# A change to a kernel

A Trainium2 kernel in raw Bass. Each change is traced through the code before it is run; then its result is given, and at the end why.

## The inputs

From the reference program:

~~~python
kernel_name = 'mk_prb_d1_jaxref_r8_e23d6b'
~~~

The reference program's inputs, by name, type and shape:

~~~text
L0_attn_x: float32 [16, 256, 128]
L0_attn_w_q: float32 [128, 128]
L0_attn_s_q: float32 []
L0_attn_b_q: float32 [128]
L0_attn_w_k: float32 [128, 128]
L0_attn_s_k: float32 []
L0_attn_b_k: float32 [128]
L0_attn_w_v: float32 [128, 128]
L0_attn_s_v: float32 []
L0_attn_b_v: float32 [128]
L0_attn_w_o: float32 [128, 128]
L0_attn_s_o: float32 []
L0_attn_b_o: float32 [128]
L0_ffn_k0: bool [256, 512]
L0_ffn_k1: bool [512, 512]
L0_ffn_k2: bool [512, 128]
L0_ffn_s0: float32 []
L0_ffn_s1: float32 []
L0_ffn_s2: float32 []
~~~

## The kernel

This version passes the check below. Parts that the changes do not touch are left out, as marked.

~~~python
import itertools
from contextlib import ExitStack
import concourse.bass as bass
from concourse import mybir
BATCH, SEQ, HID = 16, 256, 128
HEADS, DH = 16, 8
HALF = HEADS // 2
PAIRS = HEADS // 2
FEAT = 512
P = 128
TT = SEQ // P
FB = FEAT // P
QPARTS, KPARTS = 3, 2
ROWS = DH * QPARTS * KPARTS
MROWS = ROWS + QPARTS
TILE = P // 2
COLS = HALF * SEQ
HROWS = QPARTS * HALF
GROUP = 4
GROUPS = HEADS // GROUP
VC = 32
TURN = 32
EPS = 1e-5
EXP_SCALE = float(DH) ** -0.5
X_UP = 2.0 ** 12
W0_DOWN = 2.0 ** -4
W1_DOWN = 2.0 ** -9
XN_MOST = 11.32
K_UP = 2.0 ** 14
FFN_SCALE = 2.0 * 2.0 * 2.0 / (X_UP * W0_DOWN * W1_DOWN)
EXP_LAG = 8
PE_AT = {"maxT0": 5, "maxT1": 9, "o": 22, "q": -10, "l2": -1, "k": -9, "l1_3": -3, "l1_0": -7, "l0a": -10,
         "ctx1": 16, "ctx2": 16, "ctx0": 12, "v": 1, "l1_1": -5, "l1_2": -6, "xT": -13, "l0b": -9}
ACT_AT = {"q_mid": -7, "q": -10, "max0": 5, "v": 1, "ffn": -1, "r1a": -5, "max1": 8, "xT": -13, "r0b": -9,
          "r1b": -3, "r0a": -10, "k": -9}
DVE_AT = {"r0a": -9, "meanvar": -20, "r1b": -2, "r1a": -4, "stats": -22, "turned1": 17, "turned2": 17, "r0b": -8,
          "outs": 22, "back": 20, "rden": 19, "turned0": 13}
POOL_AT = {"q_lo": -6, "k_lo": -8, "split0": 4, "split1": 7, "q_rest": -7, "xT_lo": -11, "norm": -18,
           "xres": -12, "ctxn": 19, "y": 3}
SP_AT = {"rows": -3, "max0": 7, "k_store": -5, "q_store": -4, "x": -24, "out": 24, "max1": 11}
FFN_WORK = ("l0a", "l0b", "l1_0", "l1_1", "l1_2", "l1_3", "l2", "r0a", "r0b", "r1a", "r1b", "ffn", "y")
FFN_LATER = {0: -7, 1: -1, BATCH - 2: 8, BATCH - 1: 8}
INPUT_WORK = ("norm", "xT", "xT_lo")
INPUT_LATER = {1: -22}
LAST_LATER = {"ctx0": 1, "ctx2": 4, "v": 2, "maxT1": -1, "l1_1": -1, "l1_2": 4, "l1_3": 2, "r1b": 2, "l2": 4, "ffn": 4}
LAST_WORK = ("ctx2", "turned2")
FIRST_SLOT = -40
END_SLOT = BATCH * PAIRS + 30
L1_BLOCKS = ("l1_0", "l1_1", "l1_2", "l1_3")
BANK = {"l0a": 0, "l1_0": 0, "maxT0": 0, "maxT1": 1, "xT": 1, "o": 1, "l0b": 1, "v": 1, "k": 2, "l1_2": 2,
        "l2": 3, "q": 3, "ctx0": 3, "ctx1": 3, "ctx2": 2}
def slot_of(table, work, b):
    later = FFN_LATER if work in FFN_WORK else INPUT_LATER if work in INPUT_WORK else {}
    last = LAST_LATER.get(work, 0) if b == BATCH - 1 else 0
    return PAIRS * b + table[work] + later.get(b, 0) + last
def stands(work, b):
    return b == BATCH - 1 or work not in LAST_WORK
def due(table, s):
    return [(work, b) for work in table for b in range(BATCH) if stands(work, b) and slot_of(table, work, b) == s]
def pair_in(s):
    return [divmod(s, PAIRS)] if 0 <= s < PAIRS * BATCH else []
def at_least(eng, sem, v):
    if v > 0:
        eng.wait_ge(sem, v)
def build(nc, x, w4, bqkv, bo, sc7, k0, k1, k2, out):
    f32, bf16, f16, u8 = mybir.dt.float32, mybir.dt.bfloat16, mybir.dt.float16, mybir.dt.uint8
    ALU, ACT, AX = mybir.AluOpType, mybir.ActivationFunctionType, mybir.AxisListType
    q_scratch = nc.dram_tensor("q_scratch", (2, QPARTS, 2 * DH, HALF, SEQ), bf16, kind="Internal").ap()
    k_scratch = nc.dram_tensor("k_scratch", (2, KPARTS, 2 * DH, HALF, SEQ), f16, kind="Internal").ap()
    with ExitStack() as ctx:
        def sb(name, shape, dt):
            return ctx.enter_context(nc.sbuf_tensor(name, shape, dt))
        def sem(name):
            return ctx.enter_context(nc.semaphore(name))
        w_sb = sb("w_sb", [P, 4, HID], f32)
        bqkv_sb = sb("bqkv_sb", [P, 3], f32)
        bo_sb = sb("bo_sb", [P, HID], f32)
# ... lines 78 to 80 left out
        k0_sb = sb("k0_sb", [P, 2, FEAT], u8)
        k1_sb = sb("k1_sb", [P, FB, FEAT], u8)
        k2_sb = sb("k2_sb", [P, FB, HID], u8)
        w0d = sb("w0d", [P, FEAT], f16)
        w0 = sb("w0", [P, FEAT], f16)
        w1 = sb("w1", [P, FB, FEAT], f16)
# ... lines 87 to 100 left out
        stats = sb("stats", [P, TT, 6], f32)
        meanvar = sb("meanvar", [P, TT, 2], f32)
# ... lines 103 to 108 left out
        xres = [sb(f"xres{n}", [P, TT, HID], f32) for n in range(3)]
        xT = [sb(f"xT{n}", [P, SEQ], f32) for n in range(2)]
        xT_hi = [sb(f"xT_hi{n}", [P, SEQ], f16) for n in range(3)]
        xT_lo = [sb(f"xT_lo{n}", [P, SEQ], f16) for n in range(3)]
# ... lines 113 to 123 left out
        r0_hi = sb("r0_hi", [P, FB, SEQ], f16)
        r0_lo = sb("r0_lo", [P, FB, SEQ], f16)
        r1_hi = sb("r1_hi", [P, FB, SEQ], f16)
        r1_lo = sb("r1_lo", [P, FB, SEQ], f16)
        ffn = [sb(f"ffn{n}", [P, TT, HID], f32) for n in range(2)]
# ... lines 129 to 133 left out
        ctxn = sb("ctxn", [P, SEQ // TURN, GROUPS, DH], f32)
        ctxT = sb("ctxT", [P, SEQ], f32)
        outs = [sb(f"outs{n}", [P, TT, HID], f32) for n in range(2)]
        max_pair = ctx.enter_context(nc.psum_tensor("max_pair", [P, 4 * SEQ], f32))
        exp_pair = ctx.enter_context(nc.psum_tensor("exp_pair", [P, 4 * SEQ], f32))
        work = [ctx.enter_context(nc.psum_tensor(f"work{n}", [P, 2 * SEQ], f32)) for n in range(4)]
        def max_banks(b, p):
            return exp_pair if b == 0 and p % 2 else max_pair
        def exp_banks(b, p):
            return max_pair if b == BATCH - 1 and p % 2 else exp_pair
        def psum(name):
            return work[BANK[name]]
        attn_weights_loaded = sem("attn_weights_loaded")
# ... lines 147 to 170 left out
        w0_ready = sem("w0_ready")
        w1_ready = sem("w1_ready")
# ... lines 173 to 181 left out
        xT_psum = sem("xT_psum")
        xT_copied = sem("xT_copied")
        xT_split = sem("xT_split")
        q_psum = sem("q_psum")
        k_psum = sem("k_psum")
        q_scaled = sem("q_scaled")
        k_scaled = sem("k_scaled")
# ... lines 189 to 192 left out
        q_mid_ready = sem("q_mid_ready")
        q_lo_ready = sem("q_lo_ready")
        max_psum = sem("max_psum")
        max_ready = sem("max_ready")
        max_split_step = sem("max_split_step")
        max_part_zeroed = sem("max_part_zeroed")
        max_parts_ready = sem("max_parts_ready")
        maxT_psum = sem("maxT_psum")
        max_rows_ready = sem("max_rows_ready")
        v_psum = sem("v_psum")
        v_ready = sem("v_ready")
        l0_psum = sem("l0_psum")
        r0_hi_ready = sem("r0_hi_ready")
        r0_ready = sem("r0_ready")
        l1_psum = sem("l1_psum")
        r1_hi_ready = sem("r1_hi_ready")
        r1_ready = sem("r1_ready")
        l2_psum = sem("l2_psum")
        ffn_ready = sem("ffn_ready")
        y_ready = sem("y_ready")
        exp_psum = sem("exp_psum")
        probs_ready = sem("probs_ready")
        ctx_psum = sem("ctx_psum")
        ctx_turned = sem("ctx_turned")
        rden_ready = sem("rden_ready")
        ctxn_ready = sem("ctxn_ready")
        ctxT_ready = sem("ctxT_ready")
        o_psum = sem("o_psum")
        out_ready = sem("out_ready")
        N_ATTN_DMAS = 3
        N_FFN_DMAS = 3
        LOADS = 16 * 2 * 2 * KPARTS
        MAX_LOADS = 16 * 2
        block = ctx.enter_context(nc.Block())
        def part_rows(par, part):
            first = par * TILE + part * DH * QPARTS
            return slice(first, first + DH * QPARTS)
        def store_q(eng, b):
            at_least(eng, rows_loaded[(b - 2) % 3], LOADS * ((b - 2) // 3 + 1) if b >= 2 else 0)
            eng.wait_ge(q_hi_ready, b + 1)
            eng.wait_ge(q_mid_ready, b + 1)
            eng.wait_ge(q_lo_ready, b + 1)
            eng.dma_start(q_scratch[b % 2].rearrange("r d e t -> (d e) r t"), q_part[:, :, :]
                          ).then_inc(q_stored[b % 2], 16)
        def store_k(eng, b):
            at_least(eng, rows_loaded[(b - 2) % 3], LOADS * ((b - 2) // 3 + 1) if b >= 2 else 0)
            eng.wait_ge(k_hi_ready, b + 1)
            eng.wait_ge(k_lo_ready, b + 1)
            eng.dma_start(k_scratch[b % 2].rearrange("r d e t -> (d e) r t"), k_part[:, :, :]
                          ).then_inc(k_stored[b % 2], 16)
        def load_k(eng, b):
            eng.wait_ge(k_stored[b % 2], 16 * (b // 2 + 1))
            at_least(eng, exp_psum, PAIRS * (b - 2))
            for par, part in itertools.product(range(2), range(KPARTS)):
                src = k_scratch[b % 2, part, par * DH:(par + 1) * DH].rearrange("d e t -> d (e t)")
                eng.dma_start(k_rows[b % 3][part_rows(par, part), :],
                              src.unsqueeze(1).to_broadcast([DH, QPARTS, COLS])).then_inc(rows_loaded[b % 3], 16)
        def load_q(eng, b):
            eng.wait_ge(q_stored[b % 2], 16 * (b // 2 + 1))
            at_least(eng, exp_psum, PAIRS * (b - 2))
            for par, part in itertools.product(range(2), range(KPARTS)):
                src = q_scratch[b % 2, :, par * DH:(par + 1) * DH].rearrange("r d e t -> d r (e t)")
                eng.dma_start(q_rows[b % 3][part_rows(par, part), :], src).then_inc(rows_loaded[b % 3], 16)
        @block.sync
        def _(sp):
            def load_x(b):
                at_least(sp, xn_ready, b - 1)
                at_least(sp, xres_ready, b - 1)
                sp.dma_start(xin[b % 2][:, :, :], x[b:b + 1, :, :].rearrange("a (t p) c -> p (a t) c", p=P)
                             ).then_inc(x_loaded[b % 2], 16)
            def store_max(b, half):
                sp.wait_ge(max_rows_ready, 2 * b + half + 1)
                for par in range(2):
                    sp.dma_start(q_rows[b % 3][par * TILE + ROWS:par * TILE + MROWS,
                                               half * COLS // 2:(half + 1) * COLS // 2],
                                 max_rows[half][par * HROWS:(par + 1) * HROWS, :]).then_inc(max_rows_loaded[half], 16)
            def store_out(b):
                sp.wait_ge(out_ready, b + 1)
                sp.dma_start(out[b:b + 1, :, :].rearrange("a (t p) c -> p (a t) c", p=P),
                             outs[b % 2][:, :, :]).then_inc(out_stored[b % 2], 16)
            def load_weights():
                u32 = mybir.dt.uint32
                for dst, src, loaded in (
                        (w_sb[:, :, :], w4, attn_weights_loaded),
                        (sc_sb[:, :], sc7.to_broadcast([P, 7]), attn_weights_loaded),
                        (bqkv_sb[:, :], bqkv, attn_weights_loaded),
                        (k0_sb[:, :, :].bitcast(u32), k0.rearrange("(a p) f -> p a f", p=P), ffn_weights_loaded),
                        (k1_sb[:, :, :].bitcast(u32), k1.rearrange("(a p) f -> p a f", p=P), ffn_weights_loaded),
                        (k2_sb[:, :, :].bitcast(u32), k2.rearrange("(a p) f -> p a f", p=P), ffn_weights_loaded),
                        (bo_sb[:, :], bo.to_broadcast([P, HID]), bo_loaded)):
                    sp.dma_start(dst, src).then_inc(loaded, 16)
            load_x(0)
            load_weights()
            load_x(1)
            store_k(sp, 0)
            store_q(sp, 0)
            load_q(sp, 0)
            sp.wait_ge(ones_ready, 3)
            for n in range(3):
                for par in range(2):
                    sp.dma_start(k_rows[n][par * TILE + ROWS:par * TILE + MROWS, :],
                                 ones[:, :].rearrange("r (x t) -> r x t", x=1).to_broadcast([QPARTS, HALF, SEQ])
                                 ).then_inc(ones_loaded, 16)
            for s in range(FIRST_SLOT, END_SLOT):
                for job, b in due(SP_AT, s):
                    if job == "max0":
                        store_max(b, 0)
                    elif job == "max1":
                        store_max(b, 1)
                    elif job == "q_store" and b > 0:
                        store_q(sp, b)
                    elif job == "k_store" and b > 0:
                        store_k(sp, b)
                    elif job == "rows" and b > 0:
                        load_k(sp, b)
                        load_q(sp, b)
                    elif job == "x" and b > 1:
                        load_x(b)
                    elif job == "out":
                        store_out(b)
            for n in range(2):
                sp.wait_ge(out_stored[n], 16 * BATCH // 2)
        def split_xT(engine, eng, b):
            eng.wait_ge(xT_copied, 2 * b + 2)
            at_least(eng, l0_psum, 2 * (b - 2))
            engine.tensor_tensor(xT_lo[b % 3][:, :], xT[b % 2][:, :], xT_hi[b % 3][:, :], ALU.subtract
                                 ).then_inc(xT_split, 1)
        def split_k(engine, eng, b):
            eng.wait_ge(k_hi_ready, b + 1)
            engine.tensor_tensor(k_part[:, 1, :], qk[:, 1, :], k_part[:, 0, :], ALU.subtract).then_inc(k_lo_ready, 1)
        def rest_q(engine, eng, b):
            eng.wait_ge(q_hi_ready, b + 1)
            engine.tensor_tensor(q_rest[:, :], qk[:, 0, :], q_part[:, 0, :], ALU.subtract).then_inc(q_rest_ready, 1)
        def split_q(engine, eng, b):
            eng.wait_ge(q_mid_ready, b + 1)
            engine.tensor_tensor(q_part[:, 2, :], q_rest[:, :], q_part[:, 1, :], ALU.subtract).then_inc(q_lo_ready, 1)
        def split_max(engine, eng, b, half):
# ... lines 330 to 335 left out
            if b == 0:
                eng.wait_ge(max_part_zeroed, 1)
            engine.tensor_copy(part[:, 0], full).then_inc(max_split_step, 1)
            eng.wait_ge(max_split_step, done + 1)
            engine.tensor_tensor(rest, full, part[:, 0], ALU.subtract).then_inc(max_split_step, 1)
            eng.wait_ge(max_split_step, done + 2)
            engine.tensor_copy(part[:, 1], rest).then_inc(max_split_step, 1)
            eng.wait_ge(max_split_step, done + 3)
            engine.tensor_tensor(part[:, 2], rest, part[:, 1], ALU.subtract).then_inc(max_parts_ready, 1)
        @block.gpsimd
        def _(pool):
# ... lines 347 to 354 left out
            def add_residual(b):
                pool.wait_ge(ffn_ready, b + 1)
                pool.wait_ge(xres_ready, b + 1)
                at_least(pool, out_ready, b - 2)
                nc.gpsimd.tensor_tensor(y[b % 3][:, :, :], ffn[b % 2][:, :, :], xres[b % 3][:, :, :], ALU.add
                                        ).then_inc(y_ready, 1)
            def add_bias(b):
                if b == 0:
                    pool.wait_ge(bo_all_ready, 1)
                pool.wait_ge(x_loaded[b % 2], 16 * (b // 2 + 1))
                at_least(pool, y_ready, b - 2)
                nc.gpsimd.tensor_tensor(xres[b % 3][:, :, :], xin[b % 2][:, :, :],
                                        bo_all[:, :, :].to_broadcast([P, TT, HID]), ALU.add).then_inc(xres_ready, 1)
# ... lines 368 to 430 left out
        def _(act):
# ... lines 432 to 439 left out
            def copy_maxima(b, half):
                act.wait_ge(maxT_psum, 2 * b + half + 1)
                at_least(act, max_rows_loaded[half], MAX_LOADS * b)
                src = psum(f"maxT{half}")[:, :].bitcast(bf16)
                nc.scalar.activation(max_rows[half][:, :], src[0:2 * HROWS, 0:P], ACT.Copy
                                     ).then_inc(max_rows_ready, 1)
            def copy_xT(b):
                act.wait_ge(xT_psum, b + 1)
                at_least(act, v_psum, b - 1)
                at_least(act, l0_psum, 2 * (b - 2))
                bank = psum("xT")[:, 0:SEQ]
                nc.scalar.activation(xT[b % 2][:, :], bank, ACT.Copy, scale=X_UP).then_inc(xT_copied, 1)
                nc.scalar.activation(xT_hi[b % 3][:, :], bank, ACT.Copy, scale=X_UP).then_inc(xT_copied, 1)
            def scale_q(b):
                act.wait_ge(q_psum, b + 1)
                at_least(act, q_rest_ready, b)
                nc.scalar.activation(qk[:, 0, :], psum("q")[:, 0:SEQ], ACT.Identity, scale=rows_scale[:, 0:1],
                                     bias=k_bias[:, 0:1]).then_inc(q_scaled, 1)
            def cut_q_hi(b):
                act.wait_ge(q_scaled, b + 1)
                at_least(act, q_stored[(b - 1) % 2], 16 * ((b - 1) // 2 + 1))
                nc.scalar.activation(q_part[:, 0, :], qk[:, 0, :], ACT.Copy).then_inc(q_hi_ready, 1)
            def cut_q_mid(b):
                act.wait_ge(q_rest_ready, b + 1)
                nc.scalar.activation(q_part[:, 1, :], q_rest[:, :], ACT.Copy).then_inc(q_mid_ready, 1)
            def scale_k(b):
                act.wait_ge(k_psum, b + 1)
                at_least(act, k_lo_ready, b)
                nc.scalar.activation(qk[:, 1, :], psum("k")[:, 0:SEQ], ACT.Identity, scale=rows_scale[:, 1:2],
                                     bias=k_bias[:, 1:2]).then_inc(k_scaled, 1)
            def cut_k_hi(b):
                act.wait_ge(k_scaled, b + 1)
                at_least(act, k_stored[(b - 1) % 2], 16 * ((b - 1) // 2 + 1))
                nc.scalar.activation(k_part[:, 0, :], qk[:, 1, :], ACT.Copy).then_inc(k_hi_ready, 1)
            def relu_hi(k, bank, dst, ready):
                nc.scalar.activation(dst[:, 2 * k:2 * k + 2, :].rearrange("p m t -> p (m t)"), bank[:, :],
                                     ACT.Relu).then_inc(ready, 1)
            def relu0(b, k):
                act.wait_ge(l0_psum, 2 * b + k + 1)
                at_least(act, l1_psum, 2 * b)
                relu_hi(k, psum(f"l0{'ab'[k]}"), r0_hi, r0_hi_ready)
            def relu1(b, k):
                act.wait_ge(l1_psum, 2 * b + k + 1)
                at_least(act, l2_psum, b)
                relu_hi(k, psum(f"l1_{2 * k}"), r1_hi, r1_hi_ready)
            def copy_v(b):
                act.wait_ge(v_psum, b + 1)
                at_least(act, ctx_psum, 2 * (b - 1))
                if b == 0:
                    act.wait_ge(v_ones_ready, 2)
                    act.wait_ge(sc_down_ready, 1)
                nc.scalar.activation(
                    v_ext[b % 2][:, :, :, 0:DH],
                    psum("v")[:, 0:TT * HID].rearrange("p (t h d) -> p t h d", t=TT, d=DH), ACT.Copy,
                    scale=sc_down[:, 2:3]).then_inc(v_ready, 1)
            def scale_ffn(b):
                if b == 0:
                    act.wait_ge(ffn_scale_ready, 1)
                act.wait_ge(l2_psum, b + 1)
                at_least(act, y_ready, b - 1)
                nc.scalar.activation(ffn[b % 2][:, :, :].rearrange("p t c -> p (t c)"), psum("l2")[:, 0:TT * HID],
                                     ACT.Copy, scale=ffn_scale[:, :]).then_inc(ffn_ready, 1)
            def second_layer_weights(half):
                blocks = slice(half * FB // 2, (half + 1) * FB // 2)
                act.wait_ge(setup_step, 3)
                act.wait_ge(ffn_weights_loaded, 16 * N_FFN_DMAS)
                nc.scalar.activation(w1[:, blocks, :], k1_sb[:, blocks, :], ACT.Identity, scale=sgn[:, 5:6],
                                     bias=sgn[:, 6:7]).then_inc(w1_ready, 1)
            act.wait_ge(half_ready, 2)
            nc.scalar.activation(table_load[:, :], eps[:, :], ACT.Exp)
            act.wait_ge(attn_weights_loaded, 16 * N_ATTN_DMAS)
            nc.scalar.activation(wk_abs[:, :], w_sb[:, 1, :], ACT.Abs).then_inc(wk_abs_ready, 1)
            act.wait_ge(ones_ready, 2)
            nc.scalar.activation(bv_cols[:, :], ones_sq[:, :], ACT.Copy, scale=bqkv_sb[:, 2:3]
# ... lines 514 to 554 left out
        def _(dve):
            def token_stats(b):
                dve.wait_ge(x_loaded[b % 2], 16 * (b // 2 + 1))
                at_least(dve, meanvar_ready, TT * b)
                for t in range(TT):
                    nc.vector.bn_stats(stats[:, t, :], xin[b % 2][:, t, :]).then_inc(ln_step, 1)
            def mean_and_variance(b):
                dve.wait_ge(ln_step, TT * (b + 1))
                at_least(dve, xn_ready, b)
                for t in range(TT):
                    nc.vector.bn_aggr(meanvar[:, t, :], stats[:, t, :]).then_inc(meanvar_ready, 1)
            def maxima(b, p):
                dve.wait_ge(max_psum, PAIRS * b + p + 1)
                if p % GROUP == 0:
                    at_least(dve, max_parts_ready, 2 * (b - 1) + p // GROUP + 1)
                nc.vector.tensor_reduce(out=neg_max[:, p // GROUP, :, p % GROUP, :],
                                        in_=max_banks(b, p)[:, :].rearrange("p (x q k) -> p x q k", x=2, q=TT),
                                        op=ALU.max, axis=AX.X, negate=True).then_inc(max_ready, 1)
            def turn_context(b, half):
                dve.wait_ge(ctx_psum, 2 * b + half + 1)
                at_least(dve, ctxn_ready, b)
                nc.vector.transpose(turned[:, 2 * half:2 * half + 2, :, :].rearrange("p g b c -> p (g b c)"),
                                    psum("ctx0")[:, :]).then_inc(ctx_turned, 1)
            def denominators(b):
                dve.wait_ge(ctx_turned, 2 * b + 2)
                at_least(dve, ctxn_ready, b)
                nc.vector.reciprocal(rden[:, :, :], turned[:, :, :, DH]).then_inc(rden_ready, 1)
            def turn_last_group(g):
                dve.wait_ge(ctx_psum, 2 * BATCH + g - 2)
                at_least(dve, ctxn_ready, BATCH - 1)
                bank = psum("ctx1" if g == 2 else "ctx2")
                nc.vector.transpose(turned[:, g, :, :].rearrange("p b c -> p (b c)"), bank[:, 0:SEQ]
                                    ).then_inc(ctx_turned, 1)
            def normalise_last(first, n):
                done = 2 * BATCH if first == 0 else 2 * BATCH + 1
                groups = slice(first, first + n)
                dve.wait_ge(ctx_turned, done)
                nc.vector.reciprocal(rden[:, groups, :], turned[:, groups, :, DH]).then_inc(tail_step, 1)
                dve.wait_ge(tail_step, 1 if first == 0 else 2)
                at_least(dve, ctxT_ready, BATCH - 1)
                last = nc.vector.tensor_tensor(
                    ctxn[:, :, groups, :].rearrange("p b g d -> p g b d"), turned[:, groups, :, 0:DH],
                    rden[:, groups, :].unsqueeze(3).to_broadcast([P, n, SEQ // TURN, DH]), ALU.mult)
                if first:
                    last.then_inc(ctxn_ready, 1)
            def turn_back(b):
                dve.wait_ge(ctxn_ready, b + 1)
                at_least(dve, o_psum, b)
                nc.vector.transpose(ctxT[:, :], ctxn[:, :, :, :].rearrange("p b g d -> p (b g d)")
                                    ).then_inc(ctxT_ready, 1)
            def relu_lo(k, bank, hi, lo, ready):
                nc.vector.scalar_tensor_tensor(
                    out=lo[:, 2 * k:2 * k + 2, :].rearrange("p m t -> p (m t)"), in0=bank[:, :], scalar=0.0,
                    in1=hi[:, 2 * k:2 * k + 2, :].rearrange("p m t -> p (m t)"),
                    op0=ALU.max, op1=ALU.subtract).then_inc(ready, 1)
            def rest0(b, k):
                dve.wait_ge(r0_hi_ready, 2 * b + k + 1)
                at_least(dve, l1_psum, 2 * b)
                relu_lo(k, psum(f"l0{'ab'[k]}"), r0_hi, r0_lo, r0_ready)
            def rest1(b, k):
                dve.wait_ge(r1_hi_ready, 2 * b + k + 1)
                at_least(dve, l2_psum, b)
                relu_lo(k, psum(f"l1_{2 * k}"), r1_hi, r1_lo, r1_ready)
            def result(b):
                dve.wait_ge(o_psum, b + 1)
                dve.wait_ge(y_ready, b + 1)
                at_least(dve, out_stored[b % 2], 16 * (b // 2))
                nc.vector.scalar_tensor_tensor(
                    out=outs[b % 2][:, :, :].rearrange("p t c -> p (t c)"), in0=psum("o")[:, 0:TT * HID],
                    scalar=sc_sb[:, 3:4], in1=y[b % 3][:, :, :].rearrange("p t c -> p (t c)"),
                    op0=ALU.mult, op1=ALU.add).then_inc(out_ready, 1)
            def row_scales():
                u32 = mybir.dt.uint32
                sk = sc_sb[:, 1:2]
                nc.vector.tensor_scalar(sc_down[:, :], sc_sb[:, 0:3], 1.0 / X_UP, None, ALU.mult
                                        ).then_inc(sc_down_ready, 1)
                nc.vector.scalar_tensor_tensor(out=k_bias[:, 0:1], in0=bqkv_sb[:, 1:2], scalar=-1.0,
                                               in1=bqkv_sb[:, 1:2], op0=ALU.mult, op1=ALU.max
# ... lines 633 to 667 left out
            def first_layer_weights():
                dve.wait_ge(ffn_weights_loaded, 16 * N_FFN_DMAS)
                nc.vector.tensor_tensor(w0d[:, :], k0_sb[:, 0, :], k0_sb[:, 1, :], ALU.subtract
                                        ).then_inc(setup_step, 1)
                dve.wait_ge(setup_step, 4)
                nc.vector.tensor_scalar(w0[:, :], w0d[:, :], sgn[:, 4:5], None, ALU.mult).then_inc(w0_ready, 1)
            def second_layer_weights(half):
                blocks = slice(half * FB // 2, (half + 1) * FB // 2)
                dve.wait_ge(ffn_weights_loaded, 16 * N_FFN_DMAS)
                nc.vector.tensor_scalar(w1[:, blocks, :], k1_sb[:, blocks, :], sgn[:, 5:6], sgn[:, 6:7],
                                        ALU.mult, ALU.add).then_inc(w1_ready, 1)
            def third_layer_weights():
                nc.vector.scalar_tensor_tensor(out=ffn_scale[:, :], in0=sgn[:, 2:3], scalar=FFN_SCALE,
# ... lines 681 to 686 left out
            def output_bias():
                dve.wait_ge(bias_psum, 1)
                dve.wait_ge(bo_loaded, 16)
                nc.vector.scalar_tensor_tensor(out=bo_all[:, 0, :], in0=exp_pair[:, 2 * SEQ:2 * SEQ + HID],
                                               scalar=sc_sb[:, 3:4], in1=bo_sb[:, :], op0=ALU.mult, op1=ALU.add).then_inc(bo_all_ready, 1)
# ... lines 692 to 696 left out
            for t in range(TT):
                last = nc.vector.tensor_scalar(xn[:, t, :], xin[0][:, t, :], meanvar[:, t, 0:1],
                                               rstd[:, t:t + 1], ALU.subtract, ALU.mult)
            last.then_inc(xn_ready, 1)
            dve.wait_ge(attn_weights_loaded, 16 * N_ATTN_DMAS)
            row_scales()
# ... lines 703 to 713 left out
            for s in range(FIRST_SLOT, END_SLOT):
# ... lines 715 to 718 left out
                for job, b in due(DVE_AT, s):
                    if job == "turned0":
                        turn_context(b, 0)
                    elif job == "turned1" and b < BATCH - 1:
                        turn_context(b, 1)
                    elif job == "rden" and b < BATCH - 1:
                        denominators(b)
                    elif job == "turned1":
                        turn_last_group(2)
                        normalise_last(0, 3)
                    elif job == "turned2":
                        turn_last_group(3)
                        normalise_last(3, 1)
                    elif job == "back":
                        turn_back(b)
                    elif job == "r0a":
                        rest0(b, 0)
                    elif job == "r0b":
                        rest0(b, 1)
                    elif job == "r1a":
                        rest1(b, 0)
                    elif job == "r1b":
                        rest1(b, 1)
                    elif job == "outs":
                        result(b)
                    elif job == "stats" and b > 1:
                        token_stats(b)
                    elif job == "meanvar" and b > 1:
                        mean_and_variance(b)
        @block.tensor
        def _(pe):
            mm = nc.tensor.matmul
            EMPTIED = {"xT": (xT_copied, 2, 2), "q": (q_scaled, 1, 1), "k": (k_scaled, 1, 1),
                       "l0a": (r0_ready, 2, 1), "l0b": (r0_ready, 2, 2), "l1_0": (r1_ready, 2, 1),
                       "l1_2": (r1_ready, 2, 2), "l2": (ffn_ready, 1, 1), "v": (v_ready, 1, 1),
                       "maxT0": (max_rows_ready, 2, 1), "maxT1": (max_rows_ready, 2, 2),
                       "ctx0": (ctx_turned, 2, 1), "ctx1": (ctx_turned, 2, 2), "ctx2": (ctx_turned, 2, 3), "o": (out_ready, 1, 1)}
            EARLY = ("xT", "k", "q")
            def place(work, b):
                early = b == 0 and work in EARLY
                return (early and EARLY.index(work) - 1000 or slot_of(PE_AT, work, b), list(PE_AT).index(work))
            FILLS = [sorted((place(work, b), work, b) for work in BANK if BANK[work] == n for b in range(BATCH) if stands(work, b))
                     for n in range(4)]
            def take_bank(work, b):
                fills = FILLS[BANK[work]]
                at = fills.index((place(work, b), work, b))
                if at:
                    _, before, at_batch = fills[at - 1]
                    emptied, per_batch, k = EMPTIED[before]
                    pe.wait_ge(emptied, per_batch * at_batch + k)
                return psum(work)
            def tile_rows(rows, b, head, lines):
                base, c = head % 2 * TILE, head // 2 * SEQ
                return rows[b % 3][base:base + lines, c:c + SEQ]
            def max_scores(b, p):
                if p == 0:
# ... lines 775 to 778 left out
                if b == 0:
                    at_least(pe, max_ready, p - 1)
                else:
                    pe.wait_ge(max_ready, PAIRS * b + p)
                bank = max_banks(b, p)
                for qt in range(TT):
                    for par in range(2):
                        q, k = (tile_rows(rows, b, 2 * p + par, ROWS) for rows in (q_rows, k_rows))
                        last = mm(bank[:, (2 * par + qt) * SEQ:(2 * par + qt + 1) * SEQ], q[:, qt * P:(qt + 1) * P],
                                  k, start=True, stop=True)
                last.then_inc(max_psum, 1)
            def exp_scores(b, p):
                if p % GROUP == 0:
# ... lines 792 to 801 left out
                for kt in range(TT):
                    for par in range(2):
                        q, k = (tile_rows(rows, b, 2 * p + par, MROWS) for rows in (q_rows, k_rows))
                        last = mm(bank[:, (2 * par + kt) * SEQ:(2 * par + kt + 1) * SEQ], k[:, kt * P:(kt + 1) * P],
                                  q, start=True, stop=True)
                last.then_inc(exp_psum, 1)
            def context(b, half):
                if b == BATCH - 1 and half == 1:
                    last_context(2, "ctx1")
                    return
                pe.wait_ge(probs_ready, PAIRS * b + PAIRS // 2 * (half + 1))
                if half == 0:
                    pe.wait_ge(v_ready, b + 1)
                bank = take_bank(f"ctx{half}", b)
                for g, kt, j in itertools.product(range(2), range(TT), range(GROUP)):
                    head = GROUP * g + j
                    last = mm(bank[VC * j:VC * (j + 1), g * SEQ:(g + 1) * SEQ],
                              v_ext[b % 2][:, kt, HALF * half + head, :], probs[half][:, head, kt, :],
                              start=kt == 0, stop=kt == TT - 1)
                last.then_inc(ctx_psum, 1)
            def last_context(g, name):
                b = BATCH - 1
                pe.wait_ge(probs_ready, PAIRS * b + 2 * (g + 1))
                bank = take_bank(name, b)
                for kt, j in itertools.product(range(TT), range(GROUP)):
                    head = GROUP * g + j
                    last = mm(bank[VC * j:VC * (j + 1), 0:SEQ], v_ext[b % 2][:, kt, head, :],
                              probs[1][:, head % HALF, kt, :], start=kt == 0, stop=kt == TT - 1)
                last.then_inc(ctx_psum, 1)
            def maxima_to_rows(b, half):
                pe.wait_ge(max_parts_ready, 2 * b + half + 1)
                bank = take_bank(f"maxT{half}", b)[:, :].bitcast(bf16)
                nc.tensor.transpose(bank[:, 0:P], max_part[:, half, :], ident16[:, :]).then_inc(maxT_psum, 1)
            def turn_x(b):
                pe.wait_ge(xn_ready, b + 1)
                bank = take_bank("xT", b)
                for t in range(TT):
                    last = nc.tensor.transpose(bank[:, t * P:(t + 1) * P], xn[:, t, :], ident[:, :])
                last.then_inc(xT_psum, 1)
            def project(b, work, n, ready):
                pe.wait_ge(xT_copied, 2 * b + 1)
                bank = take_bank(work, b)
                mm(bank[:, 0:SEQ], w_sb[:, n, :], xT[b % 2][:, :], start=True, stop=True).then_inc(ready, 1)
            def project_v(b):
                bank = take_bank("v", b)
                for t in range(TT):
                    last = mm(bank[:, t * HID:(t + 1) * HID], xT[b % 2][:, t * P:(t + 1) * P], w_sb[:, 2, :],
                              start=True, stop=True)
                last.then_inc(v_psum, 1)
            def layer0(b, k):
                if b == 0:
                    pe.wait_ge(w0_ready, 1)
                pe.wait_ge(xT_split, b + 1)
                bank = take_bank(f"l0{'ab'[k]}", b)
                for m in range(2):
                    c = (2 * k + m) * P
                    for n, part in enumerate((xT_hi, xT_lo)):
                        last = mm(bank[:, m * SEQ:(m + 1) * SEQ], w0[:, c:c + P], part[b % 3][:, :],
                                  start=n == 0, stop=n == 1)
                last.then_inc(l0_psum, 1)
            def layer1(b, m):
                if b == 0:
                    pe.wait_ge(w1_ready, 2)
                bank = take_bank(f"l1_{m}", b) if m % 2 == 0 else psum(f"l1_{m - 1}")
                for kk in range(FB):
                    if kk % 2 == 0:
                        pe.wait_ge(r0_ready, 2 * b + kk // 2 + 1)
                    for n, part in enumerate((r0_hi, r0_lo)):
                        last = mm(bank[:, (m % 2) * SEQ:(m % 2 + 1) * SEQ], w1[:, kk, m * P:(m + 1) * P],
                                  part[:, kk, :], start=kk == n == 0, stop=kk == FB - 1 and n == 1)
                if m % 2:
                    last.then_inc(l1_psum, 1)
            def layer2(b):
                if b == 0:
                    pe.wait_ge(w2_ready, 1)
                bank = take_bank("l2", b)
                for t in range(TT):
                    for kk in range(FB):
                        if kk % 2 == 0:
                            pe.wait_ge(r1_ready, 2 * b + kk // 2 + 1)
                        for n, part in enumerate((r1_hi, r1_lo)):
                            last = mm(bank[:, t * HID:(t + 1) * HID], part[:, kk, t * P:(t + 1) * P], w2[:, kk, :],
                                      start=kk == n == 0, stop=kk == FB - 1 and n == 1)
                last.then_inc(l2_psum, 1)
            def project_out(b):
                pe.wait_ge(ctxT_ready, b + 1)
                bank = take_bank("o", b)
                for t in range(TT):
                    last = mm(bank[:, t * HID:(t + 1) * HID], ctxT[:, t * P:(t + 1) * P], w_sb[:, 3, :],
                              start=True, stop=True)
                last.then_inc(o_psum, 1)
            def keep_warm(n):
                for _ in range(n):
                    nc.tensor.transpose(exp_pair[:, 0:P], ident[:, :], ident[:, :])
            pe.wait_ge(ident_ready, 2)
            keep_warm(16)
            pe.wait_ge(attn_weights_loaded, 16 * N_ATTN_DMAS)
            pe.wait_ge(wk_abs_ready, 1)
            pe.wait_ge(ones_ready, 1)
            mm(exp_pair[:, 0:1], wk_abs[:, :], ones_col[:, :], start=True, stop=True).then_inc(k_sum_psum, 1)
            turn_x(0)
            project(0, "k", 1, k_psum)
            project(0, "q", 0, q_psum)
            pe.wait_ge(bv_cols_ready, 1)
            mm(exp_pair[:, 2 * SEQ:2 * SEQ + HID], bv_cols[:, :], w_sb[:, 3, :], start=True, stop=True).then_inc(bias_psum, 1)
            for s in range(FIRST_SLOT, END_SLOT):
                for b, p in pair_in(s):
                    max_scores(b, p)
                for b, p in pair_in(s - EXP_LAG):
                    exp_scores(b, p)
                for job, b in due(PE_AT, s):
                    if job == "ctx0":
                        context(b, 0)
                    elif job == "ctx1":
                        context(b, 1)
                    elif job == "ctx2":
                        last_context(3, "ctx2")
                    elif job == "maxT0":
                        maxima_to_rows(b, 0)
                    elif job == "maxT1":
                        maxima_to_rows(b, 1)
                    elif job == "xT" and b > 0:
                        turn_x(b)
                    elif job == "q" and b > 0:
                        project(b, "q", 0, q_psum)
                    elif job == "k" and b > 0:
                        project(b, "k", 1, k_psum)
                    elif job == "v":
                        project_v(b)
                    elif job == "o":
                        project_out(b)
                    elif job == "l0a":
                        layer0(b, 0)
                    elif job == "l0b":
                        layer0(b, 1)
                    elif job == "l2":
                        layer2(b)
                    elif job in L1_BLOCKS:
                        layer1(b, L1_BLOCKS.index(job))
def kernel(L0_attn_x, L0_attn_w_q, L0_attn_s_q, L0_attn_b_q, L0_attn_w_k, L0_attn_s_k, L0_attn_b_k,
           L0_attn_w_v, L0_attn_s_v, L0_attn_b_v, L0_attn_w_o, L0_attn_s_o, L0_attn_b_o,
           L0_ffn_k0, L0_ffn_k1, L0_ffn_k2, L0_ffn_s0, L0_ffn_s1, L0_ffn_s2):
    import numpy as np
    import concourse.bacc as bacc
    from concourse.bass_utils import run_bass_kernel_spmd
    def by_parity_dim_head(a):
        a = np.asarray(a)
        return np.moveaxis(a.reshape(a.shape[:-1] + (HALF, 2, DH)), -3, -1).reshape(a.shape)
    def by_tile_group(a):
        a = np.asarray(a)
        return np.swapaxes(a.reshape((GROUPS, GROUP, DH) + a.shape[1:]), 0, 1).reshape(a.shape)
    w4 = np.stack([by_parity_dim_head(np.asarray(L0_attn_w_q).T), by_parity_dim_head(np.asarray(L0_attn_w_k).T),
                   np.asarray(L0_attn_w_v).T, by_tile_group(np.asarray(L0_attn_w_o).T)], axis=1)
    arrays = {
        "x": np.asarray(L0_attn_x),
        "w4": w4,
        "bqkv": np.stack([by_parity_dim_head(L0_attn_b_q), by_parity_dim_head(L0_attn_b_k), by_tile_group(L0_attn_b_v)],
                         axis=1),
        "bo": np.asarray(L0_attn_b_o)[None, :],
        "sc7": np.stack([np.asarray(v).reshape(()) for v in (
            L0_attn_s_q, L0_attn_s_k, L0_attn_s_v, L0_attn_s_o, L0_ffn_s0, L0_ffn_s1, L0_ffn_s2)])[None, :],
        "k0": np.ascontiguousarray(L0_ffn_k0).view(np.uint32),
        "k1": np.ascontiguousarray(L0_ffn_k1).view(np.uint32),
        "k2": np.ascontiguousarray(L0_ffn_k2).view(np.uint32),
    }
    arrays = {n: np.ascontiguousarray(a) for n, a in arrays.items()}
    nc = bacc.Bacc("TRN2", target_bir_lowering=False, num_devices=1)
    args = [nc.dram_tensor(n, a.shape, mybir.dt.from_np(a.dtype), kind="ExternalInput").ap()
            for n, a in arrays.items()]
    out = nc.dram_tensor("out", (BATCH, SEQ, HID), mybir.dt.float32, kind="ExternalOutput").ap()
    build(nc, *args, out)
    r = run_bass_kernel_spmd(nc, [arrays], core_ids=[0])
    return r.results[0]["out"]
~~~

## The check

Each version is built for the chip and then run in the instruction-level simulator with its race detector on. The run must end, and the outputs must be finite and agree with the reference within bounds. A version can fail by a data race, a semaphore race, a deadlock, NaN or inf, wrong values, a read of memory that it has not written, or a refusal by the build. The simulator fills memory that was never written with NaN and refuses most reads of bytes that still belong to an earlier tile. The race detector takes semaphore waits and drains, with what follows from them, as order. Queue order serves between TensorE's matmuls and transposes, except in the row-tile case below; on another engine it does not order a compute instruction's write after an earlier compute instruction's read, whatever the distance. It also counts as data races, when nothing orders them, two engines on one PSUM bank and 32-partition quadrant, reads included; two matmuls from different row tiles of one tiling mode into one bank and quadrant; and two Pool instructions in which different Q7 cores both read or both write the same 16 partitions, the cores being counted from each operand's start partition. A wait on an engine's compute instruction covers its earlier compute instructions. Most reads of SBUF or PSUM bytes last written under another tensor's name are refused, padding included.

## Change 1, to the kernel above

~~~diff
--- before.py
+++ after.py
@@ -29,26 +29,27 @@
 K_UP = 2.0 ** 14
 FFN_SCALE = 2.0 * 2.0 * 2.0 / (X_UP * W0_DOWN * W1_DOWN)
 EXP_LAG = 8
-PE_AT = {"maxT0": 5, "maxT1": 9, "o": 22, "q": -10, "l2": -1, "k": -9, "l1_3": -3, "l1_0": -7, "l0a": -10,
-         "ctx1": 16, "ctx2": 16, "ctx0": 12, "v": 1, "l1_1": -5, "l1_2": -6, "xT": -13, "l0b": -9}
-ACT_AT = {"q_mid": -7, "q": -10, "max0": 5, "v": 1, "ffn": -1, "r1a": -5, "max1": 8, "xT": -13, "r0b": -9,
-          "r1b": -3, "r0a": -10, "k": -9}
-DVE_AT = {"r0a": -9, "meanvar": -20, "r1b": -2, "r1a": -4, "stats": -22, "turned1": 17, "turned2": 17, "r0b": -8,
+PE_AT = {"maxT0": 5, "maxT1": 9, "o": 22, "l2": 2, "qk_0": -10, "qk_1": -9, "l1_3": -3, "l1_0": -7, "l0_0": -10,
+         "ctx1": 16, "ctx2": 16, "ctx0": 12, "v": 1, "l1_1": -6, "l1_2": -5, "xT": -13, "l0_1": -9}
+ACT_AT = {"q_mid": -7, "k": -9, "q": -9, "max0": 5, "v": 1, "ffn": 2, "r1a": -3, "max1": 8, "xT": -13, "r0a": -9,
+          "r0b": -9, "r1b": -3}
+DVE_AT = {"r0a": -8, "meanvar": -20, "r1a": -2, "r1b": -2, "stats": -22, "turned1": 17, "turned2": 17, "r0b": -8,
           "outs": 22, "back": 20, "rden": 19, "turned0": 13}
 POOL_AT = {"q_lo": -6, "k_lo": -8, "split0": 4, "split1": 7, "q_rest": -7, "xT_lo": -11, "norm": -18,
-           "xres": -12, "ctxn": 19, "y": 3}
+           "xres": -12, "ctxn": 19, "y": 4}
 SP_AT = {"rows": -3, "max0": 7, "k_store": -5, "q_store": -4, "x": -24, "out": 24, "max1": 11}
-FFN_WORK = ("l0a", "l0b", "l1_0", "l1_1", "l1_2", "l1_3", "l2", "r0a", "r0b", "r1a", "r1b", "ffn", "y")
+FFN_WORK = ("l0_0", "l0_1", "l1_0", "l1_1", "l1_2", "l1_3", "l2", "r0a", "r0b", "r1a", "r1b", "ffn", "y")
 FFN_LATER = {0: -7, 1: -1, BATCH - 2: 8, BATCH - 1: 8}
 INPUT_WORK = ("norm", "xT", "xT_lo")
 INPUT_LATER = {1: -22}
-LAST_LATER = {"ctx0": 1, "ctx2": 4, "v": 2, "maxT1": -1, "l1_1": -1, "l1_2": 4, "l1_3": 2, "r1b": 2, "l2": 4, "ffn": 4}
+LAST_LATER = {"ctx0": 1, "ctx2": 4, "v": 2, "maxT1": -1, "l1_2": 1, "l1_3": 2, "r1a": 2, "r1b": 2, "l2": 4, "ffn": 4}
 LAST_WORK = ("ctx2", "turned2")
 FIRST_SLOT = -40
 END_SLOT = BATCH * PAIRS + 30
-L1_BLOCKS = ("l1_0", "l1_1", "l1_2", "l1_3")
-BANK = {"l0a": 0, "l1_0": 0, "maxT0": 0, "maxT1": 1, "xT": 1, "o": 1, "l0b": 1, "v": 1, "k": 2, "l1_2": 2,
+L1_PHASES = ("l1_0", "l1_1", "l1_2", "l1_3")
+BANK = {"l0a": 0, "l1a": 0, "maxT0": 1, "maxT1": 1, "xT": 1, "o": 1, "l0b": 1, "v": 1, "k": 2, "l1b": 2,
         "l2": 3, "q": 3, "ctx0": 3, "ctx1": 3, "ctx2": 2}
+FIRST_FILL = {"l0a": "l0_0", "l0b": "l0_0", "l1a": "l1_0", "l1b": "l1_0", "q": "qk_0", "k": "qk_0"}
 def slot_of(table, work, b):
     later = FFN_LATER if work in FFN_WORK else INPUT_LATER if work in INPUT_WORK else {}
     last = LAST_LATER.get(work, 0) if b == BATCH - 1 else 0
@@ -205,6 +206,9 @@
         r0_hi_ready = sem("r0_hi_ready")
         r0_ready = sem("r0_ready")
         l1_psum = sem("l1_psum")
+        l1_part = sem("l1_part")
+        l0_halved = sem("l0_halved")
+        qk_halved = sem("qk_halved")
         r1_hi_ready = sem("r1_hi_ready")
         r1_ready = sem("r1_ready")
         l2_psum = sem("l2_psum")
@@ -481,7 +485,7 @@
             def relu1(b, k):
                 act.wait_ge(l1_psum, 2 * b + k + 1)
                 at_least(act, l2_psum, b)
-                relu_hi(k, psum(f"l1_{2 * k}"), r1_hi, r1_hi_ready)
+                relu_hi(k, psum(f"l1{'ab'[k]}"), r1_hi, r1_hi_ready)
             def copy_v(b):
                 act.wait_ge(v_psum, b + 1)
                 at_least(act, ctx_psum, 2 * (b - 1))
@@ -614,7 +618,7 @@
             def rest1(b, k):
                 dve.wait_ge(r1_hi_ready, 2 * b + k + 1)
                 at_least(dve, l2_psum, b)
-                relu_lo(k, psum(f"l1_{2 * k}"), r1_hi, r1_lo, r1_ready)
+                relu_lo(k, psum(f"l1{'ab'[k]}"), r1_hi, r1_lo, r1_ready)
             def result(b):
                 dve.wait_ge(o_psum, b + 1)
                 dve.wait_ge(y_ready, b + 1)
@@ -749,12 +753,13 @@
         def _(pe):
             mm = nc.tensor.matmul
             EMPTIED = {"xT": (xT_copied, 2, 2), "q": (q_scaled, 1, 1), "k": (k_scaled, 1, 1),
-                       "l0a": (r0_ready, 2, 1), "l0b": (r0_ready, 2, 2), "l1_0": (r1_ready, 2, 1),
-                       "l1_2": (r1_ready, 2, 2), "l2": (ffn_ready, 1, 1), "v": (v_ready, 1, 1),
+                       "l0a": (r0_ready, 2, 1), "l0b": (r0_ready, 2, 2), "l1a": (r1_ready, 2, 1),
+                       "l1b": (r1_ready, 2, 2), "l2": (ffn_ready, 1, 1), "v": (v_ready, 1, 1),
                        "maxT0": (max_rows_ready, 2, 1), "maxT1": (max_rows_ready, 2, 2),
                        "ctx0": (ctx_turned, 2, 1), "ctx1": (ctx_turned, 2, 2), "ctx2": (ctx_turned, 2, 3), "o": (out_ready, 1, 1)}
-            EARLY = ("xT", "k", "q")
-            def place(work, b):
+            EARLY = ("xT", "qk_0")
+            def place(fill, b):
+                work = FIRST_FILL.get(fill, fill)
                 early = b == 0 and work in EARLY
                 return (early and EARLY.index(work) - 1000 or slot_of(PE_AT, work, b), list(PE_AT).index(work))
             FILLS = [sorted((place(work, b), work, b) for work in BANK if BANK[work] == n for b in range(BATCH) if stands(work, b))
@@ -838,39 +843,70 @@
                 for t in range(TT):
                     last = nc.tensor.transpose(bank[:, t * P:(t + 1) * P], xn[:, t, :], ident[:, :])
                 last.then_inc(xT_psum, 1)
-            def project(b, work, n, ready):
-                pe.wait_ge(xT_copied, 2 * b + 1)
-                bank = take_bank(work, b)
-                mm(bank[:, 0:SEQ], w_sb[:, n, :], xT[b % 2][:, :], start=True, stop=True).then_inc(ready, 1)
+            LO, HI = slice(0, TILE), slice(TILE, P)
+            def project_qk(b, phase):
+                if phase == 0:
+                    pe.wait_ge(xT_copied, 2 * b + 1)
+                    q_bank, k_bank = take_bank("q", b), take_bank("k", b)
+                    mm(q_bank[:, 0:SEQ], w_sb[LO, 0, :], xT[b % 2][LO, :], start=True, stop=False)
+                    mm(k_bank[:, 0:SEQ], w_sb[HI, 1, :], xT[b % 2][HI, :], start=True, stop=False).then_inc(qk_halved, 1)
+                else:
+                    q_bank, k_bank = psum("q"), psum("k")
+                    pe.wait_ge(qk_halved, b + 1)
+                    mm(k_bank[:, 0:SEQ], w_sb[LO, 1, :], xT[b % 2][LO, :], start=False, stop=True).then_inc(k_psum, 1)
+                    mm(q_bank[:, 0:SEQ], w_sb[HI, 0, :], xT[b % 2][HI, :], start=False, stop=True).then_inc(q_psum, 1)
             def project_v(b):
                 bank = take_bank("v", b)
                 for t in range(TT):
                     last = mm(bank[:, t * HID:(t + 1) * HID], xT[b % 2][:, t * P:(t + 1) * P], w_sb[:, 2, :],
                               start=True, stop=True)
                 last.then_inc(v_psum, 1)
-            def layer0(b, k):
-                if b == 0:
-                    pe.wait_ge(w0_ready, 1)
-                pe.wait_ge(xT_split, b + 1)
-                bank = take_bank(f"l0{'ab'[k]}", b)
-                for m in range(2):
+            def layer0_half(b, k, rows, first):
+                bank = psum(f"l0{'ab'[k]}")
+                for m, (n, part) in itertools.product(range(2), enumerate((xT_hi, xT_lo))):
                     c = (2 * k + m) * P
-                    for n, part in enumerate((xT_hi, xT_lo)):
-                        last = mm(bank[:, m * SEQ:(m + 1) * SEQ], w0[:, c:c + P], part[b % 3][:, :],
-                                  start=n == 0, stop=n == 1)
-                last.then_inc(l0_psum, 1)
-            def layer1(b, m):
-                if b == 0:
-                    pe.wait_ge(w1_ready, 2)
-                bank = take_bank(f"l1_{m}", b) if m % 2 == 0 else psum(f"l1_{m - 1}")
-                for kk in range(FB):
-                    if kk % 2 == 0:
+                    yield mm(bank[:, m * SEQ:(m + 1) * SEQ], w0[rows, c:c + P], part[b % 3][rows, :],
+                             start=first and m == n == 0, stop=not first and n == 1, skip_group_check=True)
+            def layer0(b, phase):
+                if phase == 0:
+                    if b == 0:
+                        pe.wait_ge(w0_ready, 1)
+                    pe.wait_ge(xT_split, b + 1)
+                    take_bank("l0a", b)
+                    take_bank("l0b", b)
+                    for _, last in zip(layer0_half(b, 0, LO, True), layer0_half(b, 1, HI, True)):
+                        pass
+                    last.then_inc(l0_halved, 1)
+                else:
+                    pe.wait_ge(l0_halved, b + 1)
+                    for last_a, last_b in zip(layer0_half(b, 0, HI, False), layer0_half(b, 1, LO, False)):
+                        pass
+                    last_a.then_inc(l0_psum, 1)
+                    last_b.then_inc(l0_psum, 1)
+            def layer1_half(b, m, rows, first):
+                bank = psum(f"l1{'ab'[m // 2]}")
+                for kk, (n, part) in itertools.product(range(FB), enumerate((r0_hi, r0_lo))):
+                    if first and kk % 2 == 0 and n == 0:
                         pe.wait_ge(r0_ready, 2 * b + kk // 2 + 1)
-                    for n, part in enumerate((r0_hi, r0_lo)):
-                        last = mm(bank[:, (m % 2) * SEQ:(m % 2 + 1) * SEQ], w1[:, kk, m * P:(m + 1) * P],
-                                  part[:, kk, :], start=kk == n == 0, stop=kk == FB - 1 and n == 1)
-                if m % 2:
-                    last.then_inc(l1_psum, 1)
+                    yield mm(bank[:, (m % 2) * SEQ:(m % 2 + 1) * SEQ], w1[rows, kk, m * P:(m + 1) * P],
+                             part[rows, kk, :], start=first and kk == n == 0, stop=not first and kk == FB - 1 and n == 1)
+            def layer1(b, phase):
+                if phase == 0:
+                    if b == 0:
+                        pe.wait_ge(w1_ready, 2)
+                    take_bank("l1a", b)
+                    take_bank("l1b", b)
+                else:
+                    pe.wait_ge(l1_part, 3 * b + phase)
+                m = phase // 2
+                lower, upper = (LO, HI) if phase % 2 == 0 else (HI, LO)
+                for last_a, last_b in zip(layer1_half(b, m, lower, phase % 2 == 0), layer1_half(b, 2 + m, upper, phase % 2 == 0)):
+                    pass
+                if phase < 3:
+                    last_b.then_inc(l1_part, 1)
+                else:
+                    last_a.then_inc(l1_psum, 1)
+                    last_b.then_inc(l1_psum, 1)
             def layer2(b):
                 if b == 0:
                     pe.wait_ge(w2_ready, 1)
@@ -900,8 +936,8 @@
             pe.wait_ge(ones_ready, 1)
             mm(exp_pair[:, 0:1], wk_abs[:, :], ones_col[:, :], start=True, stop=True).then_inc(k_sum_psum, 1)
             turn_x(0)
-            project(0, "k", 1, k_psum)
-            project(0, "q", 0, q_psum)
+            project_qk(0, 0)
+            project_qk(0, 1)
             pe.wait_ge(bv_cols_ready, 1)
             mm(exp_pair[:, 2 * SEQ:2 * SEQ + HID], bv_cols[:, :], w_sb[:, 3, :], start=True, stop=True).then_inc(bias_psum, 1)
             for s in range(FIRST_SLOT, END_SLOT):
@@ -922,22 +958,22 @@
                         maxima_to_rows(b, 1)
                     elif job == "xT" and b > 0:
                         turn_x(b)
-                    elif job == "q" and b > 0:
-                        project(b, "q", 0, q_psum)
-                    elif job == "k" and b > 0:
-                        project(b, "k", 1, k_psum)
+                    elif job == "qk_0" and b > 0:
+                        project_qk(b, 0)
+                    elif job == "qk_1" and b > 0:
+                        project_qk(b, 1)
                     elif job == "v":
                         project_v(b)
                     elif job == "o":
                         project_out(b)
-                    elif job == "l0a":
+                    elif job == "l0_0":
                         layer0(b, 0)
-                    elif job == "l0b":
+                    elif job == "l0_1":
                         layer0(b, 1)
                     elif job == "l2":
                         layer2(b)
-                    elif job in L1_BLOCKS:
-                        layer1(b, L1_BLOCKS.index(job))
+                    elif job in L1_PHASES:
+                        layer1(b, L1_PHASES.index(job))
 def kernel(L0_attn_x, L0_attn_w_q, L0_attn_s_q, L0_attn_b_q, L0_attn_w_k, L0_attn_s_k, L0_attn_b_k,
            L0_attn_w_v, L0_attn_s_v, L0_attn_b_v, L0_attn_w_o, L0_attn_s_o, L0_attn_b_o,
            L0_ffn_k0, L0_ffn_k1, L0_ffn_k2, L0_ffn_s0, L0_ffn_s1, L0_ffn_s2):
~~~

### Trace

1. The hunks in order.
- Tables: `qk_0/qk_1`, `l0_0/l0_1` and `l1_0..l1_3` become phases; l2 and ffn move to 2, y to 4. `LAST_LATER` changes. `maxT0` moves to bank 1, names `l1a`/`l1b` replace `l1_0`/`l1_2`, and `FIRST_FILL` is added.
- Semaphores `l1_part`, `l0_halved`, `qk_halved` are added.
- `relu1` and `rest1` read banks `l1a`/`l1b`.
- `EMPTIED`, `EARLY`, `place` use the new names.
- PE bodies: `project_qk`, `layer0`, `layer1` contract 64 rows at a time (`LO`, `HI`) into two banks, then swap.
- The early calls and the PE dispatch use the new names.

2. Names. `FILLS` runs over `BANK`, and `place` maps l0a and l0b to `l0_0`, l1a and l1b to `l1_0`, q and k to `qk_0`, all in `PE_AT`. Each `BANK` key is in `EMPTIED`. `early and EARLY.index(work) - 1000` gives -1000 for xT and -999 for qk_0, both truthy. The `"qk_0" and b > 0` guards match the early calls for batch 0. The printed readers of the l1 banks are both renamed.

3. Do row tiles collide in `project_qk`? Phase 0 writes LO into bank 3 (q) and HI into bank 2 (k), with `qk_halved` on the later matmul. Phase 1 does `pe.wait_ge(qk_halved, b + 1)`, then LO into bank 2 and HI into bank 3. The Trainium skill says that row tiles need software synchronisation within one bank and that MATMULs complete in program order; the wait on the second matmul covers the first. Counts are 1 for b=0, 8 for b=7, 16 for b=15. Within a phase the banks differ. Closed.

4. Same question for `layer0`. Phase 0 interleaves LO into bank 0 and HI into bank 1, four each; `last` is the final bank 1 matmul and carries `l0_halved`. Phase 1 waits b+1 and swaps. Then `last_a` and `last_b` raise `l0_psum` to 2b+1 and 2b+2. `relu0(b, 0)` at 2b+1 reads bank 0, whose final matmul is `last_a`, issued before `last_b`; completion is in issue order on this engine. Closed.

5. Are the written-bits right? In `layer0_half`, start is set only for first, m=0, n=0. It clears the 2 KiB bank's bits in all four quadrants; m=1, n=0 meets clear bits and overwrites columns 256..511, and everything later adds. Four terms reach each half. `skip_group_check=True` goes with the unstarted m=1 group.
In `layer1_half`, phase 0 starts m=0 and phase 1 finishes it with stop at kk=3, n=1. Phase 2 starts m=1 in the same bank, which clears bits only; the finished m=0 data stays and gets no further matmul. For l1b the block is `2 + m`, so m%2 picks the same halves. Closed.

6. `l1_part` gives three increments a batch: phases 1, 2, 3 wait for 3b+1, 3b+2, 3b+3, so 1, 2, 3 for b=0, 22, 23, 24 for b=7 and 46, 47, 48 for b=15. Every swap is preceded by a wait for the other tile's half. Phase 0 follows r0_ready waits and both `take_bank` calls. Phase order holds: -7, -6, -5, -3; batch 15 runs at 121, 122, 124, 127.

7. Can another fill enter a bank between phases? Bank 1, middle batch: `l0_0(b)` at 8b-10, `l0_1(b)` at 8b-9. `o` also falls at 8b-10, but precedes `l0_0` in `PE_AT`, so it goes first in both program and `FILLS`. The rest fall at residues 1 (maxT1, v), 3 (xT), 5 (maxT0).
Batch 0: l0 at -17, -16, xT(1) at -27. Batch 1: -3, -2, v(0) at 1. Batch 14: 110, 111 with o(11) first at 110. Batch 15: 118, 119, then maxT1(14) 121, v(15) 123, maxT0(15) 125, o(13) 126, maxT1(15) 128. Nothing intrudes.

8. Bank 2: k at 8b-10..8b-9, l1b at 8b-7..8b-3. Early: l1b(0) -14..-10, k(1) -2..-1, l1b(1) 0..4, k(2) 6..7. Late: k(15) 110..111, l1b(14) 113..117, l1b(15) 121..127, ctx2 140. Bank 0 alternates l0a and l1a: -17..-16, -14..-10, -3..-2, 0..4, 6..7. Bank 3, by residue: ctx1 0, l2 2, ctx0 4, q 6..7; l2(0) is at -5, l2(1) at 9, l2(14) at 122. No overlap.

9. Do `take_bank` waits form a cycle? Take b as the current batch. `maxT0(b)` at 8b+5 needs xT(b+2) copied, ACT slot 8b+3. `o(b-2)` at 8b+6 needs `max_rows_ready` 2b+1 from ACT slot 8b+5. `l0b(b+2)` then needs out_ready from DVE slot 8b+6; DVE first does r1a/r1b(b+1), whose PE work `l1_3(b+1)` was at 8b+5 and ACT work at 8b+5. `k(b+2)` needs the same r1b. `q(b+2)` needs ctx0(b-1) turned at DVE 8b+5. `ctx0(b-1)` at 8b+4 needs `ffn(b)` at ACT 8b+2. Each points to work already issued or at the same slot without a return edge.

10. Tail: ctx0(15) 133, l2(15) 134 after turned0(15) at 133, ffn 134, ctx1(15) 136. Pool's `y(15)` is at 132, before ffn's 134: does Pool block something ffn needs? turned0(15) needs `ctxn_ready` 15, which ctxn(14) gives at 131. l2 needs r1, on DVE at 128. Pool's next printed slot is 139. The wait resolves. ctx2 takes bank 2 after r1_ready 32.

11. Buffer reuse. `relu0(b)` overwrites r0_hi after `l1_psum` 2b; both increments now come in phase 3, so 2b means all phases of b-1 are finished. For b=2, ACT 7 follows `l1_3(1)` at 4. `relu1(b)` waits `l2_psum` b: l2(b-1) at 8b-6, relu1 at 8b-3; for b=15, 122 against 127. xT[b%2] is rewritten after `v_psum` b-1, and v follows both qk phases on PE. xT_hi and xT_lo wait `l0_psum` 2(b-2), still two a batch. xres waits y_ready b-2: xres(15) at 108 needs y(12) at 100.

12. ACT order: k then q at -9, after `qk_1` at PE -9; k_psum precedes q_psum. Pool k_lo -8 and q_rest -7 follow. The ACT and Pool dispatch, `exp_scores` interior and split helpers are partly left out; their printed names are unchanged. Operands start at partitions 0 and 64 with 64 rows on both sides, output at partition 0: legal tile positions.

13. Weighing. No fault was met. The riskiest access is the swapped-tile accumulation into a bank the other row tile just wrote; `pe.wait_ge(l1_part, 3 * b + phase)`, `l0_halved` and `qk_halved` close it. Remaining risk lies in the many slot moves against left-out dispatch lines. The forecast is a pass.

Verdict before the run: it passes the check (chance of passing: 86 in 100).

### Result

The version passed the check.

## Why change 1 passed

A near version deadlocked:

~~~text
DeadlockException: Deadlock detected!
simulate(): machine quiescent with 8 timeline(s) still parked — deadlock:
  Core 0: ACT waits for PE, PE waits for ACT.
  Core 0: ACT is stuck at I-1437 (EventSemaphore, just before kernel.py:472): k_psum (Sem147) is 3 and must be >= 4. PE I-3794 (Matmult, kernel.py:856) would add 1, but comes 17 instructions after I-3773, where PE is stuck; 12 more instructions would add to it.
  Core 0: PE is stuck at I-3773 (EventSemaphore, just before kernel.py:919): q_scaled (Sem148) is 3 and must be >= 4. ACT I-1444 (Activation, kernel.py:460) would add 1, but comes 5 instructions after I-1437, where ACT is stuck; 12 more instructions would add to it.
[cut]
~~~

From that version to this one:

~~~diff
--- before.py
+++ after.py
@@ -30,12 +30,12 @@
 FFN_SCALE = 2.0 * 2.0 * 2.0 / (X_UP * W0_DOWN * W1_DOWN)
 EXP_LAG = 8
-PE_AT = {"maxT0": 5, "maxT1": 9, "o": 22, "l2": -1, "qk_0": -10, "qk_1": -9, "l1_3": -3, "l1_0": -7, "l0_0": -10,
+PE_AT = {"maxT0": 5, "maxT1": 9, "o": 22, "l2": 2, "qk_0": -10, "qk_1": -9, "l1_3": -3, "l1_0": -7, "l0_0": -10,
          "ctx1": 16, "ctx2": 16, "ctx0": 12, "v": 1, "l1_1": -6, "l1_2": -5, "xT": -13, "l0_1": -9}
-ACT_AT = {"q_mid": -7, "k": -9, "q": -9, "max0": 5, "v": 1, "ffn": -1, "r1a": -3, "max1": 8, "xT": -13, "r0a": -9,
+ACT_AT = {"q_mid": -7, "k": -9, "q": -9, "max0": 5, "v": 1, "ffn": 2, "r1a": -3, "max1": 8, "xT": -13, "r0a": -9,
           "r0b": -9, "r1b": -3}
 DVE_AT = {"r0a": -8, "meanvar": -20, "r1a": -2, "r1b": -2, "stats": -22, "turned1": 17, "turned2": 17, "r0b": -8,
           "outs": 22, "back": 20, "rden": 19, "turned0": 13}
 POOL_AT = {"q_lo": -6, "k_lo": -8, "split0": 4, "split1": 7, "q_rest": -7, "xT_lo": -11, "norm": -18,
-           "xres": -12, "ctxn": 19, "y": 3}
+           "xres": -12, "ctxn": 19, "y": 4}
 SP_AT = {"rows": -3, "max0": 7, "k_store": -5, "q_store": -4, "x": -24, "out": 24, "max1": 11}
 FFN_WORK = ("l0_0", "l0_1", "l1_0", "l1_1", "l1_2", "l1_3", "l2", "r0a", "r0b", "r1a", "r1b", "ffn", "y")
~~~

The split projection holds two banks over two slots. `project_qk(b, 0)` takes bank 3 for q at 8b-10, and only `project_qk(b, 1)` at 8b-9 finishes it. Any other fill of bank 3 dispatched in between would have `take_bank` wait for `q_scaled`, which needs a `q_psum` still behind it on PE's in-order queue.

`"l2": 2` in `PE_AT` keeps that gap empty. `l2(b)` falls at 8b+2 in middle batches, while q(b+1) occupies 8b-2 to 8b-1 and q(b+2) 8b+6 to 8b+7. The shifted l2 slots, -5, 9, 122 and 134, are clear too.

The near version had `"l2": -1`. There qk_0(3) is at slot 14, l2(2) at 15 and qk_1(3) at 15, with `"l2"` listed before `"qk_1"`. The message fits: PE waits for `q_scaled` >= 4, and ACT waits for `k_psum` >= 4, whose Matmult I-3794 comes after PE's stuck I-3773. The message does not name l2; the wait value and `FILLS` order give it. Earlier trips escaped: l2(0) was at -8, and l2(1) at 6 shared its slot with qk_0(2) but came first in the table.

The rule comes from the code: `take_bank` waits for the previous fill to be emptied. The unsplit kernel issued each projection in one call, so nothing could fall inside it.

On a chip. No chip run of this version is shown, and a pass in the simulator leaves that open.

The trace in hindsight. The forecast was right. Step 8 decided it by placing bank 3 by residue, with l2 at 2 and q at 6 to 7, plus the l2 exceptions -5, 9 and 122; step 10 gives 134 for batch 15. Step 7 had asked the same question for bank 1. Step 9 followed the cross-engine waits. Step 13 called the swapped-tile accumulation riskiest; the near run shows the slot of l2 was the nearer danger, already closed in step 8. Step 12 leaned on left-out ACT and Pool dispatch lines, as step 13 admitted; the result settles that doubt for the simulator.

To carry over. When one accumulation into a shared PSUM bank is split into two scheduled phases, list every other fill of that bank by slot and same-slot table order, edge batches included, and check that none is issued between the phases.
